# A change to a kernel

A Trainium2 kernel in raw Bass. Each change is traced through the code before it is run; then its result is given, and at the end why.

## The inputs

From the reference program:

~~~python
kernel_name = 'mk_macaron_d1_jaxref_r8_6a0c5b'
_drawn_inputs = setup_inputs
def setup_inputs(seed: int=0):
    np.random.seed(seed)
    _w = jnp.asarray
    def _L0_attn_setup():
        import jax, jax.numpy as jnp
        import numpy as np
        D_MODEL = 128
        NUM_HEADS = 16
        HEAD_DIM = D_MODEL // NUM_HEADS
        key = jax.random.key(seed)
        ks = jax.random.split(key, 9)
        B, S = (2, 256)
        s = 1.0 / np.sqrt(D_MODEL)
        return {'x': jax.random.normal(ks[0], (B, S, D_MODEL), dtype=jnp.float32), 'Wq': jax.random.normal(ks[1], (D_MODEL, D_MODEL), dtype=jnp.float32) * s, 'bq': jnp.zeros((D_MODEL,), dtype=jnp.float32), 'Wk': jax.random.normal(ks[2], (D_MODEL, D_MODEL), dtype=jnp.float32) * s, 'bk': jnp.zeros((D_MODEL,), dtype=jnp.float32), 'Wv': jax.random.normal(ks[3], (D_MODEL, D_MODEL), dtype=jnp.float32) * s, 'bv': jnp.zeros((D_MODEL,), dtype=jnp.float32), 'Wo': jax.random.normal(ks[4], (D_MODEL, D_MODEL), dtype=jnp.float32) * s, 'bo': jnp.zeros((D_MODEL,), dtype=jnp.float32)}
    _L0_attn_in = _L0_attn_setup()
    def _L0_ffn_setup():
        import jax, jax.numpy as jnp
        import numpy as np
        D_MODEL, D_FF, N_EXPERTS, TOP_K = (128, 512, 8, 2)
        BATCH, SEQ = (2, 256)
        key = jax.random.key(seed)
        ks = jax.random.split(key, 10)
        s = 0.02
        return {'x': jax.random.normal(ks[0], (BATCH, SEQ, D_MODEL), jnp.float32), 'Wg': jax.random.normal(ks[1], (D_MODEL, N_EXPERTS), jnp.float32) * s, 'W1': jax.random.normal(ks[2], (N_EXPERTS, D_MODEL, D_FF), jnp.float32) * s, 'b1': jnp.zeros((N_EXPERTS, D_FF), jnp.float32), 'W2': jax.random.normal(ks[3], (N_EXPERTS, D_FF, D_MODEL), jnp.float32) * s, 'b2': jnp.zeros((N_EXPERTS, D_MODEL), jnp.float32), 'Ws1': jax.random.normal(ks[4], (D_MODEL, D_FF), jnp.float32) * s, 'bs1': jnp.zeros((D_FF,), jnp.float32), 'Ws2': jax.random.normal(ks[5], (D_FF, D_MODEL), jnp.float32) * s, 'bs2': jnp.zeros((D_MODEL,), jnp.float32)}
    _L0_ffn_in = _L0_ffn_setup()
    _d = {'L0_attn_x': _L0_attn_in['x'], 'L0_attn_Wq': _L0_attn_in['Wq'], 'L0_attn_bq': _L0_attn_in['bq'], 'L0_attn_Wk': _L0_attn_in['Wk'], 'L0_attn_bk': _L0_attn_in['bk'], 'L0_attn_Wv': _L0_attn_in['Wv'], 'L0_attn_bv': _L0_attn_in['bv'], 'L0_attn_Wo': _L0_attn_in['Wo'], 'L0_attn_bo': _L0_attn_in['bo'], 'L0_ffn_Wg': _L0_ffn_in['Wg'], 'L0_ffn_W1': _L0_ffn_in['W1'], 'L0_ffn_b1': _L0_ffn_in['b1'], 'L0_ffn_W2': _L0_ffn_in['W2'], 'L0_ffn_b2': _L0_ffn_in['b2'], 'L0_ffn_Ws1': _L0_ffn_in['Ws1'], 'L0_ffn_bs1': _L0_ffn_in['bs1'], 'L0_ffn_Ws2': _L0_ffn_in['Ws2'], 'L0_ffn_bs2': _L0_ffn_in['bs2']}
    _x0 = _d['L0_attn_x']
    _d['L0_attn_x'] = jax.random.normal(jax.random.fold_in(jax.random.key(seed), 1), (8, 512, 128), dtype=_x0.dtype)
    del _x0
    return _d
def setup_inputs(seed=0):
    import zlib
    import numpy as np
    out = dict(_drawn_inputs(seed))
    spreads = {'L0_attn_bq': (0.0, 0.724),
     'L0_attn_bk': (0.0, 0.8),
     'L0_attn_bv': (0.0, 0.1),
     'L0_attn_bo': (0.0, 0.1),
     'L0_ffn_b1': (0.0, 0.38),
     'L0_ffn_b2': (0.0, 0.1),
     'L0_ffn_bs1': (0.0, 0.281),
     'L0_ffn_bs2': (0.0, 0.1)}
    factors = {}
    for name, (base, spread) in spreads.items():
        noise = np.random.default_rng([zlib.crc32(name.encode()), seed]).standard_normal(out[name].shape)
        drawn = base * np.exp(spread * noise) if base else spread * noise
        out[name] = jnp.asarray(drawn.astype(out[name].dtype))
    for name, factor in factors.items():
        out[name] = (out[name] * factor).astype(out[name].dtype)
    return out
~~~

## The kernel

This version passes the check below. Parts that the changes do not touch are left out, as marked.

~~~python
from contextlib import ExitStack
import concourse.bass as bass
from concourse import mybir
F32 = mybir.dt.float32
F32R = mybir.dt.float32r
BF16 = mybir.dt.bfloat16
U32 = mybir.dt.uint32
I32 = mybir.dt.int32
ALU = mybir.AluOpType
ACT = mybir.ActivationFunctionType
AX = mybir.AxisListType
P = 128
def wait(eng, sem, value):
    if not isinstance(value, int) or value > 0:
        eng.wait_ge(sem, value)
def exists(k, count):
    return not isinstance(k, int) or 0 <= k < count
def steps(eng, first, last, loop_from, loop_to, body):
    for k in range(first, loop_from):
        body(k, k % 2, k // 2)
    if loop_to > loop_from:
        with eng.Fori(loop_from // 2, loop_to // 2) as i:
            for par in range(2):
                body(i * 2 + par, par, i)
    for k in range(loop_to, last):
        body(k, k % 2, k // 2)
def macaron(nc, x_in, Wq, bq, Wk, bk, Wv, bv, Wo, bo, Wg, W1, b1, W2, b2, Ws1, bs1, Ws2, bs2, out):
    BATCH, SEQ, D = x_in.shape
    E, _, F = W1.shape
    H = 16
    HD = D // H
    SCALE = 1.0 / float(HD) ** 0.5
    TOP = 2
    T = BATCH * SEQ
    NT = T // P
    QT = SEQ // P
    BLK = 512
    SUB = BLK // P
    FC = F // P
    NSH = T // BLK
    NEX = TOP * T // BLK + E
    SLOTS = NEX * BLK
    LOGBLK = BLK.bit_length() - 1
    G = 4
    R = H // G
    RP = P // R
# ... lines 47 to 49 left out
    xs = nc.dram_tensor("sorted_rows", (SLOTS, D), F32, kind="Internal").ap()
    ys = nc.dram_tensor("expert_rows", (SLOTS, D), F32, kind="Internal").ap()
    HK = 3 * HD
    q_dram, k_dram = [[nc.dram_tensor(f"{n}_stacks_{par}", (H, HK, SEQ), F32, kind="Internal").ap()
                       for par in range(2)] for n in ("q", "k")]
    zero_dram = nc.dram_tensor("zeros", (P - R * HK, SEQ), F32, kind="Internal").ap()
    nmax_dram = [nc.dram_tensor(f"neg_max_{g}", (R * 2, QT * P), F32, kind="Internal").ap() for g in range(G)]
    ctx = ExitStack()
    with ctx:
        def sb(name, shape, dt=F32):
            return ctx.enter_context(nc.sbuf_tensor("sb_" + name, shape, dt))
        def sem(name):
            return ctx.enter_context(nc.semaphore(name))
        def sem2(name):
            return [sem(f"{name}_{i}") for i in range(2)]
# ... lines 65 to 67 left out
        iota_e = sb("iota_e", [P, E])
        iota_b = sb("iota_b", [1, NEX])
        neg_half = sb("neg_half", [P, QT])
        ones_row = sb("ones_row", [1, P])
        scan_one = sb("scan_one", [P, E * NT])
        wq = sb("wq", [P, D]); wk = sb("wk", [P, D]); wv = sb("wv", [P, D]); wo = sb("wo", [P, D])
        bq_col = sb("bq_col", [P, 1]); bk_col = sb("bk_col", [P, 1]); bqs_col = sb("bqs_col", [P, 1])
        bv_row = sb("bv_row", [1, D]); bo_row = sb("bo_row", [1, D])
        wg = sb("wg", [P, E]); wg_hi = sb("wg_hi", [P, E], F32R); wg_lo = sb("wg_lo", [P, E], F32R)
        b1_col = sb("b1_col", [P, E * FC]); b2_col = sb("b2_col", [P, E])
        bs1_col = sb("bs1_col", [P, FC]); bs2_col = sb("bs2_col", [P, 1])
        X = sb("X", [P, NT, D])
        xn = sb("xn", [P, NT, D])
        bn = sb("bn", [P, 2, QT, 6]); mv = sb("mv", [P, 2, QT, 2])
        vare = sb("vare", [P, QT]); rstd = sb("rstd", [P, 2, QT])
        xT = sb("xT", [P, 2 * NSH, BLK], F32R)
# ... lines 84 to 104 left out
        picked = sb("picked", [P, 2, QT, 2, D])
        q_st = xb
        k_st = xT[:, :, :].rearrange("p (g r) n -> p g r n", r=R)
        MAX_ROW = R * HK
# ... lines 109 to 111 left out
        RING = 8
        probs = sb("probs", [P, RING, SEQ])
        ctx_raw = sb("ctx_raw", [P, SEQ]); rden = sb("rden", [P, QT, R])
        ctx_n = sb("ctx_n", [P, QT, D]); ctxT = sb("ctxT", [P, SEQ])
        nmax = sb("nmax", [P, 2, R, QT]); nmax_parts = sb("nmax_parts", [P, 2, R, 2, QT])
        nmaxT = sb("nmaxT", [R * 2 * QT, P], F32R)
        bank = ctx.enter_context(nc.psum_tensor("banks", [P, 8, BLK], F32))
# ... lines 119 to 121 left out
        def sems(tag, names):
            return {n: sem(f"{n}_{tag}") for n in names.split()}
        rt, sh, ex = [], [], []
# ... lines 125 to 127 left out
            s["picked"] = sem2(f"picked_{f}")
# ... lines 129 to 133 left out
                    s["loaded"] = sem2(f"loaded_{kind}{f}")
                    s["stored"] = sem2(f"stored_{kind}{f}")
                group.append(s)
        at = sems("att", "init stats mv var rstd xn nmax_parts s_ps s_read st_ps probs pv_ps ctx_raw rden "
                         "nmaxT_ps nmaxT turn_ps turned ctxT_ps ctxT o_ps added v_ps v xT_ps xT q_ps q k_ps k "
                         "q_z k_z q_hi k_hi")
        nmax_out = sem("nmax_out")
# ... lines 141 to 143 left out
        block = ctx.enter_context(nc.Block())
        def alone(eng):
            eng.sem_inc(aside, 1)
        H_BANK, O_BANK, T_BANK, Y_BANK = 0, 4, 6, 7
        L_BANK = T_BANK
# ... lines 149 to 238 left out
        def act_blocks(act, s, f, count, routed):
# ... lines 240 to 274 left out
            if routed:
                act.wait_ge(rt[f]["blk"], 1)
                x_hi(0, 0)
            steps(act, 0, count + 1, 2, count - 2, body)
        def tile(k, j=0):
            return slice(k + j, k + j + 1) if isinstance(k, int) else bass.ds(k + j, 1)
        def dve_stats(dve, s, t, par, n):
            alone(dve)
            for j in range(QT):
                dve.bn_stats(bn[:, par, j, :], X[:, tile(t * QT, j), :].rearrange("p o d -> p (o d)")).then_inc(s["stats"], 1)
            dve.wait_ge(s["stats"], QT * (n + 1))
            wait(dve, s["xn"], QT * (n - 1))
            alone(dve)
            for j in range(QT):
                dve.bn_aggr(mv[:, par, j, :], bn[:, par, j, :]).then_inc(s["mv"], 1)
        def pool_rstd(pool, s, t, par):
            pool.wait_ge(s["mv"], QT * (t + 1))
            wait(pool, s["rstd"], t)
            pool.tensor_scalar(vare[:, :], mv[:, par, :, 1], 1e-5, None, ALU.add).then_inc(s["var"], 1)
            pool.wait_ge(s["var"], t + 1)
            pool.tensor_tensor(rstd[:, par, :], vare[:, :], neg_half[:, :], ALU.pow).then_inc(s["rstd"], 1)
        def dve_norm(dve, s, t, par, to):
            dve.wait_ge(s["rstd"], t + 1)
            for j in range(QT):
                dve.tensor_scalar(xn[:, to + j, :], X[:, tile(t * QT, j), :].rearrange("p o d -> p (o d)"),
                                  mv[:, par, j, 0:1], rstd[:, par, j:j + 1], ALU.subtract, ALU.mult)\
                   .then_inc(s["xn"], 1)
        def dve_route(dve, f):
            s = rt[f]
            if f == 0:
                dve.wait_ge(x_loaded, 16)
            dve_stats(dve, s, 0, 0, 0)
            for t in range(NSH):
                if t + 1 < NSH:
                    dve_stats(dve, s, t + 1, (t + 1) % 2, t + 1)
                dve_norm(dve, s, t, t % 2, SUB * t)
                if t:
                    dve_xT_lo(dve, s, t - 1)
            dve_xT_lo(dve, s, NSH - 1)
            dve.wait_ge(s["logit_ps"], NSH)
            dve.tensor_copy(logits[:, :, :].rearrange("p t e -> p (t e)"), bank[:, L_BANK, 0:NT * E])\
               .then_inc(s["logits"], 1)
# ... lines 317 to 373 left out
        def dve_xT_lo(dve, s, t):
            dve.wait_ge(s["xT_hi"], t + 1)
            dve.tensor_tensor(xT_lo[:, t, :], bank[:, t % 2, :], xT_hi[:, t, :].bitcast(F32), ALU.subtract)\
               .then_inc(s["xT_lo"], 1)
        def dve_blocks(dve, s, count, routed):
            def w1(k, par, half):
                dve.wait_ge(s["loaded"][par], 48 * (half + 1))
                wait(dve, s["h_ps"], FC * (k - 1))
                dve.tensor_copy(w1_hi[:, par, :, :], w1_raw[:, par, :].rearrange("d (p c) -> d c p", c=FC))\
                   .then_inc(s["w1_hi"], 1)
# ... lines 384 to 388 left out
            def x_lo(k, par):
                dve.wait_ge(s["x_hi"], k + 1)
                dve.tensor_tensor(xb_lo[:, par, :], bank[:, T_BANK, :], xb_hi[:, par, :].bitcast(F32), ALU.subtract)\
                   .then_inc(s["x_lo"], 1)
# ... lines 393 to 423 left out
                w1(0, 0, 0)
                x_lo(0, 0)
            steps(dve, 0, count + 2, 2, count - 2, body)
        def dve_combine(dve, s, t, par, half, n):
            dve.wait_ge(s["picked"][par], 16 * 2 * QT * (half + 1))
            for e in range(2):
                for j in range(QT):
                    x = X[:, tile(t * QT, j), :].rearrange("p o d -> p (o d)")
                    if e:
                        dve.wait_ge(s["combined"], 2 * QT * n + j + 1)
                    dve.scalar_tensor_tensor(x, picked[:, par, j, e, :], gate[:, e, tile(t * QT, j)], x,
                                             ALU.mult, ALU.add).then_inc(s["combined"], 1)
            dve.wait_ge(s["combined"], 2 * QT * (n + 1))
        def pool_route(pool, f):
            s = rt[f]
            for t in range(NSH):
                pool_rstd(pool, s, t, t % 2)
# ... lines 441 to 450 left out
            def w1(k, par):
                pool.wait_ge(s["w1_hi"], k + 1)
                pool.tensor_tensor(w1_lo[:, par, :, :], w1_raw[:, par, :].rearrange("d (p c) -> d c p", c=FC),
                                   w1_hi[:, par, :, :].bitcast(F32), ALU.subtract).then_inc(s["w1_lo"], 1)
# ... lines 455 to 481 left out
        def sp_blocks(sp, s, f, count):
# ... lines 483 to 496 left out
            def store(k, par):
# ... lines 498 to 500 left out
                sp.dma_start(ys[rows_k, :].rearrange("(s p) d -> p s d", p=P), y_rows[:, par, :, :])\
                  .then_inc(s["stored"][par], 16)
            def body(k, par, half):
                if exists(k, count):
                    load(k, par, half)
                if exists(k - 4, count):
                    store(k - 4, par)
            sp.wait_ge(rt[f]["blk"], 1)
            sp.wait_ge(rt[f]["scattered"], 16 * 2 * NT)
            steps(sp, 0, count + 4, 4, count, body)
        FIRST_ROUND, ROUNDS = -2, BATCH + 1
        ST_BANK, S_BANK, CTX_BANK, MISC_BANK = 0, 2, 6, 7
        STEPS = G * QT * R
        MISC = {2: ("nmaxT", 0, 1), 6: ("turn", -1, G - 1), 9: ("ctxT", -1, 0), 12: ("v", 1, 0), 15: ("o", -1, 0),
                18: ("nmaxT", 0, 2), 24: ("turn", 0, 0), 34: ("nmaxT", 0, 3), 40: ("turn", 0, 1),
                44: ("xT", 2, 0), 47: ("q", 2, 0), 50: ("nmaxT", 1, 0), 54: ("k", 2, 0), 57: ("turn", 0, 2)}
        READ = {"nmaxT": "nmaxT", "turn": "turned", "ctxT": "ctxT", "o": "added", "v": "v", "xT": "xT", "q": "q", "k": "k"}
        def number(what, b, g):
            return G * b + g + 1 if what in ("nmaxT", "turn") else b + 1
        def present(t, what, db, g):
            return exists(t + db, BATCH)
# ... lines 522 to 530 left out
                what, db, g = MISC[keys[i]]
                if present(u, what, db, g):
                    return what, number(what, u + db, g)
        def entry_ahead(t, s):
            ahead = s + 2 * QT * R
            return t + ahead // STEPS, ahead % STEPS
        def heads(ap, r, rows):
            return ap[RP * r:RP * r + rows]
        def pe_attention(pe):
            def scores(b, pair):
                g, qt, rp = pair // (2 * QT), pair // 2 % QT, pair % 2
                if pair % (2 * QT) == 0:
                    pe.wait_ge(stack_in[g], 16 * (R + 2) * (b + 1))
                wait(pe, at["s_read"], 2 * G * QT * b + pair - 1)
                for i in range(2):
                    r = 2 * rp + i
                    mm = pe.matmul(bank[:, S_BANK + 2 * (pair % 2) + i, :],
                                   q_st[:, g, qt * P:(qt + 1) * P], k_st[:, g, r, :], start=True, stop=True)
                mm.then_inc(at["s_ps"], 1)
            def scores_t(b, s):
                g, kt, r = s // (QT * R), s // R % QT, s % R
                if s % (QT * R) == 0:
                    pe.wait_ge(nmax_in[g], 16 * (b + 1))
                wait(pe, at["probs"], STEPS * b + s - 1)
                pe.matmul(bank[:, ST_BANK + s % 2, :], k_st[:, g, r, kt * P:(kt + 1) * P],
                          q_st[:, g, :], start=True, stop=True).then_inc(at["st_ps"], 1)
            def context(b, par, q):
                g, kt = q // QT, q % QT
                pe.wait_ge(at["probs"], STEPS * b + R * (q + 1))
                if q == 0:
                    pe.wait_ge(at["v"], b + 1)
# ... lines 562 to 567 left out
            def misc(t, par, step):
                what, db, g = MISC[step]
                b = t + db
                before = misc_before(t, step)
                if before:
                    pe.wait_ge(at[READ[before[0]]], before[1])
                o = bank[:, MISC_BANK, :]
                if what == "nmaxT":
                    pe.wait_ge(at["nmax_parts"], 2 * (G * b + g + 1))
                    mm = pe.transpose(o[0:2 * R * QT, 0:P],
                                      nmax_parts[:, g % 2].rearrange("p r h q -> p (r h q)"), ident[:, :])
                elif what == "turn":
                    pe.wait_ge(at["ctx_raw"], G * b + g + 1)
                    for j in range(QT):
                        mm = pe.transpose(o[:, j * P:(j + 1) * P], ctx_raw[:, j * P:(j + 1) * P], ident[:, :])
                elif what == "ctxT":
                    pe.wait_ge(at["turned"], G * (b + 1))
                    for j in range(QT):
                        mm = pe.transpose(o[:, j * P:(j + 1) * P], ctx_n[:, j, :], ident[:, :])
                elif what == "o":
                    pe.wait_ge(at["ctxT"], b + 1)
                    for j in range(QT):
                        pe.matmul(o[:, j * P:(j + 1) * P], ones_row[:, :], bo_row[:, :], start=True, stop=False)
                        mm = pe.matmul(o[:, j * P:(j + 1) * P], ctxT[:, j * P:(j + 1) * P], wo[:, :],
                                       start=False, stop=True)
                elif what == "v":
                    pe.wait_ge(at["xT"], b + 1)
                    for j in range(QT):
                        pe.matmul(o[:, j * P:(j + 1) * P], ones_row[:, :], bv_row[:, :], start=True, stop=False)
                        mm = pe.matmul(o[:, j * P:(j + 1) * P], xnT[:, j * P:(j + 1) * P], wv[:, :],
                                       start=False, stop=True)
                elif what == "xT":
                    pe.wait_ge(at["xn"], QT * (b + 1))
                    for j in range(QT):
                        mm = pe.transpose(o[:, j * P:(j + 1) * P], xn[:, QT * par + j, :], ident[:, :])
                elif what in ("q", "k"):
                    pe.wait_ge(at["xT"], b + 1)
                    mm = pe.matmul(o, (wq if what == "q" else wk)[:, :], xnT[:, :], start=True, stop=True)
                mm.then_inc(at[what + "_ps"], 1)
            def round_(t, par, half):
                for s in range(STEPS):
                    if exists(t, BATCH):
                        scores_t(t, s)
                    ahead, of = entry_ahead(t, s)
                    if s % 2 == 0 and exists(ahead, BATCH):
                        scores(ahead, of // 2)
                    if s == 1 and exists(t - 1, BATCH):
                        context(t - 1, 1 - par, G * QT - 1)
                    if s % R == 1 and s > R and exists(t, BATCH):
                        context(t, par, s // R - 1)
                    if s in MISC and present(t, *MISC[s]):
                        misc(t, par, s)
# ... lines 620 to 622 left out
        LOOP = (2, BATCH - 2)
        QK_PARTS = 2 * 3
        STACK_CONSTS = 1 + R
        def act_attention(act):
            def prob(b, s):
                act.wait_ge(at["st_ps"], STEPS * b + s + 1)
                wait(act, at["pv_ps"], G * QT * b + s // R - 1)
                act.activation(probs[:, s % RING, :], bank[:, ST_BANK + s % 2, :], ACT.Exp).then_inc(at["probs"], 1)
            def context_out(b, g):
                act.wait_ge(at["pv_ps"], QT * (G * b + g + 1))
                wait(act, at["turn_ps"], G * b + g)
                act.activation(ctx_raw[:, :], bank[:, CTX_BANK, :], ACT.Copy).then_inc(at["ctx_raw"], 1)
            def misc(t, par, half, step):
                what, db, g = MISC[step]
                b = t + db
                m = bank[:, MISC_BANK, :]
                act.wait_ge(at[what + "_ps"], number(what, b, g))
                if what == "ctxT":
                    act.activation(ctxT[:, :], m, ACT.Copy).then_inc(at["ctxT"], 1)
                elif what == "v":
                    v_par = 1 - par
                    act.activation(v_st[:, v_par, :, :, 0:HD].rearrange("p k h d -> p (k h) d"),
                                   m.rearrange("p (kh d) -> p kh d", d=HD), ACT.Copy).then_inc(at["v"], 1)
                elif what == "xT":
                    act.activation(xnT[:, :], m, ACT.Copy).then_inc(at["xT"], 1)
                elif what in ("q", "k"):
                    i = 0 if what == "q" else 1
                    act.activation(m, m, ACT.Identity, bias=(bqs_col if what == "q" else bk_col)[:, 0:1],
                                   scale=SCALE if what == "q" else 1.0).then_inc(at[what + "_z"], 1)
                    act.wait_ge(at[what + "_z"], b + 1)
                    wait(act, qk_out, 16 * QK_PARTS * b)
                    act.activation(qk_hi[:, i, :], m, ACT.Copy).then_inc(at[what + "_hi"], 1)
            def round_(t, par, half):
                for s in range(STEPS):
                    if s == 4 and exists(t - 1, BATCH):
                        context_out(t - 1, G - 1)
                    if s % (QT * R) == 4 and s > QT * R and exists(t, BATCH):
                        context_out(t, s // (QT * R) - 1)
                    if exists(t, BATCH):
                        prob(t, s)
                    if s in MISC and MISC[s][0] in ("ctxT", "v", "xT", "q", "k") and present(t, *MISC[s]):
                        misc(t, par, half, s)
            steps(act, FIRST_ROUND, ROUNDS, LOOP[0], LOOP[1], round_)
        def dve_attention(dve):
            def maxima(b, pair):
                g, qt, rp = pair // (2 * QT), pair // 2 % QT, pair % 2
                dve.wait_ge(at["s_ps"], 2 * G * QT * b + pair + 1)
                slot2 = S_BANK + 2 * (pair % 2)
                dve.tensor_reduce(nmax[:, g % 2, 2 * rp:2 * rp + 2, qt], bank[:, slot2:slot2 + 2, :],
                                  AX.X, ALU.max, negate=True).then_inc(at["s_read"], 1)
            def max_parts(b, g):
                n = G * b + g
                hi, lo = nmax_parts[:, g % 2, :, 0, :], nmax_parts[:, g % 2, :, 1, :]
                dve.wait_ge(at["s_read"], 2 * QT * (n + 1))
                wait(dve, at["nmaxT_ps"], n - 1)
                dve.tensor_copy(hi.bitcast(F32R), nmax[:, g % 2, :, :]).then_inc(at["nmax_parts"], 1)
                dve.wait_ge(at["nmax_parts"], 2 * n + 1)
                dve.tensor_tensor(lo.bitcast(F32R), nmax[:, g % 2, :, :], hi, ALU.subtract)\
                   .then_inc(at["nmax_parts"], 1)
            def misc(t, par, half, step):
                what, db, g = MISC[step]
                b = t + db
                m = bank[:, MISC_BANK, :]
                if what == "nmaxT":
                    n = G * b + g
                    dve.wait_ge(at["nmaxT_ps"], n + 1)
                    wait(dve, nmax_out, 16 * n)
                    dve.tensor_copy(nmaxT[:, :], m[0:2 * R * QT, 0:P]).then_inc(at["nmaxT"], 1)
                elif what == "turn":
                    n = G * b + g
                    mv4 = m.rearrange("p (q r c) -> p q r c", r=R, c=RP)
                    dve.wait_ge(at["turn_ps"], n + 1)
                    if g == 0:
                        wait(dve, at["ctxT_ps"], b)
                    dve.reciprocal(rden[:, :, :], mv4[:, :, :, HD]).then_inc(at["rden"], 1)
                    dve.wait_ge(at["rden"], n + 1)
                    dve.tensor_tensor(ctx_n[:, :, g * R * HD:(g + 1) * R * HD].rearrange("p q (r d) -> p q r d", d=HD),
                                      mv4[:, :, :, 0:HD],
                                      rden[:, :, :].unsqueeze(3).to_broadcast([P, QT, R, HD]),
                                      ALU.mult).then_inc(at["turned"], 1)
                elif what == "o":
                    dve.wait_ge(at["o_ps"], b + 1)
                    at_b = slice(b * QT, (b + 1) * QT) if isinstance(b, int) else bass.ds(b * QT, QT)
                    dve.tensor_tensor(X[:, at_b, :], m.rearrange("p (q d) -> p q d", d=D), X[:, at_b, :],
                                      ALU.add).then_inc(at["added"], 1)
                elif what in ("q", "k"):
                    dve.wait_ge(at[what + "_hi"], b + 1)
                    i = 0 if what == "q" else 1
                    dve.tensor_tensor(qk_lo[:, i, :], m, qk_hi[:, i, :].bitcast(F32), ALU.subtract)\
                       .then_inc(at[what], 1)
            def round_(t, par, half):
                for s in range(STEPS):
                    if s == 8 and exists(t + 2, BATCH):
                        dve_combine(dve, rt[0], t + 2, par, half + 1, t + 2)
                        dve_stats(dve, at, t + 2, par, t + 2)
                    if s == 28 and exists(t + 2, BATCH):
                        dve_norm(dve, at, t + 2, par, QT * par)
                    ahead, of = entry_ahead(t, s)
                    if s % 2 == 0 and exists(ahead, BATCH):
                        maxima(ahead, of // 2)
                        if of // 2 % (2 * QT) == 2 * QT - 1:
                            max_parts(ahead, of // (QT * R))
                    if s in MISC and MISC[s][0] in ("nmaxT", "turn", "o", "q", "k") and present(t, *MISC[s]):
                        misc(t, par, half, s)
            steps(dve, FIRST_ROUND, ROUNDS, LOOP[0], LOOP[1], round_)
# ... lines 728 to 730 left out
                    pool_gather(pool, 0, t)
                if t:
                    pool_rstd(pool, at, t - 1, (t - 1) % 2)
        def sp_attention(sp):
            def stack(b, par, g):
                if g == 0:
                    sp.wait_ge(qk_out, 16 * QK_PARTS * (b + 1))
                    alone(sp)
                if not isinstance(b, int) or b > 0:
                    sp.wait_ge(at["st_ps"], STEPS * (b - 1) + QT * R * (g + 1))
                    alone(sp)
                sp.dma_start(q_st[0:MAX_ROW, g, :].bitcast(F32),
                             q_dram[par][R * g:R * (g + 1)].rearrange("r x n -> (r x) n")).then_inc(stack_in[g], 16)
                sp.dma_start(q_st[MAX_ROW:P, g, :].bitcast(F32), zero_dram).then_inc(stack_in[g], 16)
                for r in range(R):
                    sp.dma_start(k_st[HK * r:HK * (r + 1), g, r, :].bitcast(F32), k_dram[par][R * g + r])\
                      .then_inc(stack_in[g], 16)
            def maxima(b, g):
                n = G * b + g
                sp.wait_ge(at["nmaxT"], n + 1)
                alone(sp)
                sp.dma_start(nmax_dram[g].rearrange("a (q p) -> (a q) p", p=P), nmaxT[:, :].bitcast(F32))\
                  .then_inc(nmax_out, 16)
                sp.wait_ge(nmax_out, 16 * (n + 1))
                alone(sp)
                sp.dma_start(q_st[MAX_ROW:MAX_ROW + 2 * R, g, :].bitcast(F32), nmax_dram[g]).then_inc(nmax_in[g], 16)
# ... lines 757 to 763 left out
            def round_(t, par, half):
# ... lines 765 to 771 left out
                if exists(t + 2, BATCH):
                    parts(t + 2, par)
            sp.wait_ge(at["init"], G)
            for r in range(R):
                row = MAX_ROW + 2 * r
# ... lines 777 to 780 left out
        def _(sp):
            sp.dma_start(X[:, :, :], x_rows.rearrange("(t p) d -> p t d", p=P)).then_inc(x_loaded, 16)
            column = lambda v: v.rearrange("(p o) -> p o", o=1)
            row = lambda v: v.rearrange("(o n) -> o n", o=1)
            loads = [(wg[:, :], Wg), (ws1_raw, Ws1), (ws2_raw, Ws2.rearrange("(p c) d -> p (c d)", c=FC)),
                     (bs1_col[:, :], bs1.rearrange("(p c) -> p c", c=FC)), (bs2_col[:, :], column(bs2)),
                     (b1_col[:, :].rearrange("p (e c) -> p e c", c=FC), b1.rearrange("e (p c) -> p e c", c=FC)),
                     (b2_col[:, :], b2.rearrange("e d -> d e")),
                     (wq[:, :], Wq), (wk[:, :], Wk), (wv[:, :], Wv), (wo[:, :], Wo),
                     (bq_col[:, :], column(bq)), (bk_col[:, :], column(bk)), (bv_row[:, :], row(bv)),
                     (bo_row[:, :], row(bo))]
            assert len(loads) == LOADS
            for to, of in loads:
                sp.dma_start(to, of, allow_slow_non_contiguous=True).then_inc(const_in, 16)
            sp.wait_ge(dve_const, 1)
            zero_rows = xs.rearrange("(z p s) d -> z p (s d)", p=P, s=2048 // D)
            for z in range(SLOTS * D // P // 2048):
                sp.dma_start(zero_rows[z], probs[:, 0:4, :].rearrange("p a n -> p (a n)")).then_inc(xs_zero, 16)
            sp.dma_start(zero_dram, probs[MAX_ROW:P, 0, :]).then_inc(stack_const, 16)
            sp_blocks(sp, ex[0], 0, NEX)
            sp_attention(sp)
            sp_blocks(sp, ex[1], 1, NEX)
            for b in range(BATCH):
                sp.wait_ge(rt[1]["combined"], 2 * QT * (b + 1))
                sp.dma_start(out_rows[b * SEQ:(b + 1) * SEQ, :].rearrange("(t p) d -> p t d", p=P),
                             X[:, b * QT:(b + 1) * QT, :]).then_inc(out_done, 16)
            sp.wait_ge(out_done, 16 * BATCH)
        @block.gpsimd
        def _(pool):
            pool.memset(ident[:, :], 0.0).then_inc(pool_const, 1)
            pool.memset(ones_bf[:, :], 1.0).then_inc(pool_const, 1)
            pool.memset(neg_half[:, :], -0.5).then_inc(pool_const, 1)
            pool.iota(iota_e[:, :], [[1, E]], 0, 0, allow_small_or_imprecise_dtypes=True).then_inc(pool_const, 1)
            pool.iota(iota_b[:, :], [[1, NEX]], 0, 0, allow_small_or_imprecise_dtypes=True).then_inc(pool_const, 1)
            pool.wait_ge(pool_const, 5)
            pool.affine_select(out=ident[:, :], in_=ident[:, :], compare_op=ALU.not_equal, fill=1.0,
                               base=0, pattern=[[-1, P]], channel_multiplier=1).then_inc(pool_const, 1)
            pool.affine_select(out=before_bf[:, :], in_=ones_bf[:, :], compare_op=ALU.is_gt, fill=0.0,
                               base=0, pattern=[[1, P]], channel_multiplier=-1).then_inc(pool_const, 1)
            pool_route(pool, 0)
            pool_scatter(pool, 0)
            pool_weights(pool, ex[0], NEX)
            pool_attention(pool)
            pool_route(pool, 1)
            pool_scatter(pool, 1)
            pool_weights(pool, ex[1], NEX)
            for b in range(BATCH):
                pool_gather(pool, 1, b)
        @block.vector
        def _(dve):
            dve.memset(probs[:, 0:4, :], 0.0).then_inc(dve_const, 1)
            dve.memset(scan_one[:, :], 1.0).then_inc(dve_const, 1)
            dve.memset(ones_row[:, :], 1.0).then_inc(dve_const, 1)
            dve.memset(v_st[:, :, :, :, :], 0.0).then_inc(dve_const, 1)
            dve.wait_ge(dve_const, 4)
            dve.memset(v_st[:, :, :, :, HD], 1.0).then_inc(dve_const, 1)
            dve.wait_ge(const_in, 16 * LOADS)
            dve.tensor_copy(wg_hi[:, :], wg[:, :]).then_inc(dve_const, 1)
            dve.tensor_copy(ws1_hi[:, :, :], ws1_raw.rearrange("d (p c) -> d c p", c=FC)).then_inc(dve_const, 1)
            dve.tensor_copy(ws2_hi[:, :, :].rearrange("p c d -> p (c d)"), ws2_raw).then_inc(dve_const, 1)
            dve.tensor_scalar(bqs_col[:, :], bq_col[:, :], SCALE, None, ALU.mult).then_inc(dve_const, 1)
            dve.memset(probs[:, 4, :], 1.0).then_inc(dve_const, 1)
            dve.wait_ge(dve_const, 10)
            dve.tensor_tensor(wg_lo[:, :], wg[:, :], wg_hi[:, :].bitcast(F32), ALU.subtract).then_inc(dve_const, 1)
            dve.tensor_tensor(ws1_lo[:, :, :], ws1_raw.rearrange("d (p c) -> d c p", c=FC),
                              ws1_hi[:, :, :].bitcast(F32), ALU.subtract).then_inc(dve_const, 1)
            dve.tensor_tensor(ws2_lo[:, :, :].rearrange("p c d -> p (c d)"), ws2_raw,
                              ws2_hi[:, :, :].rearrange("p c d -> p (c d)").bitcast(F32), ALU.subtract)\
               .then_inc(dve_const, 1)
            dve.wait_ge(pool_const, 7)
            dve_route(dve, 0)
            dve_blocks(dve, sh[0], NSH, False)
            dve_blocks(dve, ex[0], NEX, True)
            dve_attention(dve)
            dve_route(dve, 1)
            dve_blocks(dve, sh[1], NSH, False)
            dve_blocks(dve, ex[1], NEX, True)
            for b in range(BATCH):
                dve_combine(dve, rt[1], b, b % 2, b // 2, b)
        @block.scalar
        def _(act):
            act.wait_ge(const_in, 16 * LOADS)
            act_route(act, 0)
            act_blocks(act, sh[0], 0, NSH, False)
            act_blocks(act, ex[0], 0, NEX, True)
            act.wait_ge(dve_const, DVE_CONSTS)
            act_attention(act)
            act_route(act, 1)
            act_blocks(act, sh[1], 1, NSH, False)
            act_blocks(act, ex[1], 1, NEX, True)
        @block.tensor
        def _(pe):
            pe.wait_ge(pool_const, 7)
            pe.wait_ge(dve_const, DVE_CONSTS)
            pe_route(pe, 0)
            pe_blocks(pe, sh[0], NSH, False)
            pe_blocks(pe, ex[0], NEX, True)
            pe_attention(pe)
            pe_route(pe, 1)
            pe_blocks(pe, sh[1], NSH, False)
            pe_blocks(pe, ex[1], NEX, True)
LOADS = 15
DVE_CONSTS = 13
_INS = ["L0_attn_x", "L0_attn_Wq", "L0_attn_bq", "L0_attn_Wk", "L0_attn_bk", "L0_attn_Wv", "L0_attn_bv",
        "L0_attn_Wo", "L0_attn_bo", "L0_ffn_Wg", "L0_ffn_W1", "L0_ffn_b1", "L0_ffn_W2", "L0_ffn_b2",
        "L0_ffn_Ws1", "L0_ffn_bs1", "L0_ffn_Ws2", "L0_ffn_bs2"]
def kernel(**inputs):
# ... lines 888 to 893 left out
    for name in _INS:
        a = _np.ascontiguousarray(inputs[name])
        arrays[f"in_{name}_dram"] = a
        args.append(nc.dram_tensor(f"in_{name}_dram", a.shape, _mybir.dt.from_np(a.dtype), kind="ExternalInput").ap())
    shape = inputs["L0_attn_x"].shape
    args.append(nc.dram_tensor("out_0_dram", shape, _mybir.dt.float32, kind="ExternalOutput").ap())
# ... lines 900 to 903 left out
~~~

## The check

Each version is built for the chip and then run in the instruction-level simulator with its race detector on. The run must end, and the outputs must be finite and agree with the reference within bounds. A version can fail by a data race, a semaphore race, a deadlock, NaN or inf, wrong values, a read of memory that it has not written, or a refusal by the build. The simulator fills memory that was never written with NaN and refuses most reads of bytes that still belong to an earlier tile.

## Change 1, to the kernel above

~~~diff
--- before.py
+++ after.py
@@ -68,11 +68,10 @@
         iota_e = sb("iota_e", [P, E])
         iota_b = sb("iota_b", [1, NEX])
         neg_half = sb("neg_half", [P, QT])
-        ones_row = sb("ones_row", [1, P])
         scan_one = sb("scan_one", [P, E * NT])
         wq = sb("wq", [P, D]); wk = sb("wk", [P, D]); wv = sb("wv", [P, D]); wo = sb("wo", [P, D])
         bq_col = sb("bq_col", [P, 1]); bk_col = sb("bk_col", [P, 1]); bqs_col = sb("bqs_col", [P, 1])
-        bv_row = sb("bv_row", [1, D]); bo_row = sb("bo_row", [1, D])
+        bv_col = sb("bv_col", [P, 1]); bo_rows = sb("bo_rows", [P, D])
         wg = sb("wg", [P, E]); wg_hi = sb("wg_hi", [P, E], F32R); wg_lo = sb("wg_lo", [P, E], F32R)
         b1_col = sb("b1_col", [P, E * FC]); b2_col = sb("b2_col", [P, E])
         bs1_col = sb("bs1_col", [P, FC]); bs2_col = sb("bs2_col", [P, 1])
@@ -134,7 +133,7 @@
                     s["loaded"] = sem2(f"loaded_{kind}{f}")
                     s["stored"] = sem2(f"stored_{kind}{f}")
                 group.append(s)
-        at = sems("att", "init stats mv var rstd xn nmax_parts s_ps s_read st_ps probs pv_ps ctx_raw rden "
+        at = sems("att", "init biased stats mv var rstd xn nmax_parts s_ps s_read st_ps probs pv_ps ctx_raw rden "
                          "nmaxT_ps nmaxT turn_ps turned ctxT_ps ctxT o_ps added v_ps v xT_ps xT q_ps q k_ps k "
                          "q_z k_z q_hi k_hi")
         nmax_out = sem("nmax_out")
@@ -278,10 +277,12 @@
             steps(act, 0, count + 1, 2, count - 2, body)
         def tile(k, j=0):
             return slice(k + j, k + j + 1) if isinstance(k, int) else bass.ds(k + j, 1)
-        def dve_stats(dve, s, t, par, n):
-            alone(dve)
-            for j in range(QT):
-                dve.bn_stats(bn[:, par, j, :], X[:, tile(t * QT, j), :].rearrange("p o d -> p (o d)")).then_inc(s["stats"], 1)
+        def dve_stats(dve, s, t, par, n, j):
+            if j == 0:
+                alone(dve)
+            dve.bn_stats(bn[:, par, j, :], X[:, tile(t * QT, j), :].rearrange("p o d -> p (o d)"))\
+               .then_inc(s["stats"], 1)
+        def dve_aggregate(dve, s, par, n):
             dve.wait_ge(s["stats"], QT * (n + 1))
             wait(dve, s["xn"], QT * (n - 1))
             alone(dve)
@@ -293,22 +294,25 @@
             pool.tensor_scalar(vare[:, :], mv[:, par, :, 1], 1e-5, None, ALU.add).then_inc(s["var"], 1)
             pool.wait_ge(s["var"], t + 1)
             pool.tensor_tensor(rstd[:, par, :], vare[:, :], neg_half[:, :], ALU.pow).then_inc(s["rstd"], 1)
-        def dve_norm(dve, s, t, par, to):
-            dve.wait_ge(s["rstd"], t + 1)
-            for j in range(QT):
-                dve.tensor_scalar(xn[:, to + j, :], X[:, tile(t * QT, j), :].rearrange("p o d -> p (o d)"),
-                                  mv[:, par, j, 0:1], rstd[:, par, j:j + 1], ALU.subtract, ALU.mult)\
-                   .then_inc(s["xn"], 1)
+        def dve_norm(dve, s, t, par, to, j):
+            if j == 0:
+                dve.wait_ge(s["rstd"], t + 1)
+            dve.tensor_scalar(xn[:, to + j, :], X[:, tile(t * QT, j), :].rearrange("p o d -> p (o d)"),
+                              mv[:, par, j, 0:1], rstd[:, par, j:j + 1], ALU.subtract, ALU.mult)\
+               .then_inc(s["xn"], 1)
         def dve_route(dve, f):
             s = rt[f]
             if f == 0:
                 dve.wait_ge(x_loaded, 16)
-            dve_stats(dve, s, 0, 0, 0)
-            for t in range(NSH):
+            for t in range(-1, NSH):
                 if t + 1 < NSH:
-                    dve_stats(dve, s, t + 1, (t + 1) % 2, t + 1)
-                dve_norm(dve, s, t, t % 2, SUB * t)
-                if t:
+                    for j in range(QT):
+                        dve_stats(dve, s, t + 1, (t + 1) % 2, t + 1, j)
+                    dve_aggregate(dve, s, (t + 1) % 2, t + 1)
+                if t >= 0:
+                    for j in range(QT):
+                        dve_norm(dve, s, t, t % 2, SUB * t, j)
+                if t > 0:
                     dve_xT_lo(dve, s, t - 1)
             dve_xT_lo(dve, s, NSH - 1)
             dve.wait_ge(s["logit_ps"], NSH)
@@ -424,16 +428,17 @@
                 w1(0, 0, 0)
                 x_lo(0, 0)
             steps(dve, 0, count + 2, 2, count - 2, body)
-        def dve_combine(dve, s, t, par, half, n):
-            dve.wait_ge(s["picked"][par], 16 * 2 * QT * (half + 1))
-            for e in range(2):
-                for j in range(QT):
-                    x = X[:, tile(t * QT, j), :].rearrange("p o d -> p (o d)")
-                    if e:
-                        dve.wait_ge(s["combined"], 2 * QT * n + j + 1)
-                    dve.scalar_tensor_tensor(x, picked[:, par, j, e, :], gate[:, e, tile(t * QT, j)], x,
-                                             ALU.mult, ALU.add).then_inc(s["combined"], 1)
-            dve.wait_ge(s["combined"], 2 * QT * (n + 1))
+        def dve_combine(dve, s, t, par, half, n, i):
+            e, j = i // QT, i % QT
+            if i == 0:
+                dve.wait_ge(s["picked"][par], 16 * 2 * QT * (half + 1))
+            x = X[:, tile(t * QT, j), :].rearrange("p o d -> p (o d)")
+            if e:
+                dve.wait_ge(s["combined"], 2 * QT * n + j + 1)
+            dve.scalar_tensor_tensor(x, picked[:, par, j, e, :], gate[:, e, tile(t * QT, j)], x,
+                                     ALU.mult, ALU.add).then_inc(s["combined"], 1)
+            if i == 2 * QT - 1:
+                dve.wait_ge(s["combined"], 2 * QT * (n + 1))
         def pool_route(pool, f):
             s = rt[f]
             for t in range(NSH):
@@ -511,9 +516,10 @@
         FIRST_ROUND, ROUNDS = -2, BATCH + 1
         ST_BANK, S_BANK, CTX_BANK, MISC_BANK = 0, 2, 6, 7
         STEPS = G * QT * R
-        MISC = {2: ("nmaxT", 0, 1), 6: ("turn", -1, G - 1), 9: ("ctxT", -1, 0), 12: ("v", 1, 0), 15: ("o", -1, 0),
-                18: ("nmaxT", 0, 2), 24: ("turn", 0, 0), 34: ("nmaxT", 0, 3), 40: ("turn", 0, 1),
-                44: ("xT", 2, 0), 47: ("q", 2, 0), 50: ("nmaxT", 1, 0), 54: ("k", 2, 0), 57: ("turn", 0, 2)}
+        MISC = {6: ("nmaxT", 0, 1), 10: ("turn", -1, G - 1), 14: ("ctxT", -1, 0), 18: ("o", -1, 0),
+                22: ("nmaxT", 0, 2), 26: ("turn", 0, 0), 30: ("v", 1, 0), 34: ("xT", 2, 0),
+                38: ("nmaxT", 0, 3), 42: ("turn", 0, 1), 46: ("q", 2, 0), 50: ("k", 2, 0),
+                54: ("nmaxT", 1, 0), 58: ("turn", 0, 2)}
         READ = {"nmaxT": "nmaxT", "turn": "turned", "ctxT": "ctxT", "o": "added", "v": "v", "xT": "xT", "q": "q", "k": "k"}
         def number(what, b, g):
             return G * b + g + 1 if what in ("nmaxT", "turn") else b + 1
@@ -531,22 +537,22 @@
                 what, db, g = MISC[keys[i]]
                 if present(u, what, db, g):
                     return what, number(what, u + db, g)
-        def entry_ahead(t, s):
-            ahead = s + 2 * QT * R
+        def entry_ahead(t, j):
+            ahead = j + 2 * QT * R
             return t + ahead // STEPS, ahead % STEPS
         def heads(ap, r, rows):
             return ap[RP * r:RP * r + rows]
         def pe_attention(pe):
-            def scores(b, pair):
-                g, qt, rp = pair // (2 * QT), pair // 2 % QT, pair % 2
-                if pair % (2 * QT) == 0:
+            def scores(b, j):
+                g, qt, r = j // (QT * R), j // R % QT, j % R
+                if j % (QT * R) == 0:
                     pe.wait_ge(stack_in[g], 16 * (R + 2) * (b + 1))
-                wait(pe, at["s_read"], 2 * G * QT * b + pair - 1)
-                for i in range(2):
-                    r = 2 * rp + i
-                    mm = pe.matmul(bank[:, S_BANK + 2 * (pair % 2) + i, :],
-                                   q_st[:, g, qt * P:(qt + 1) * P], k_st[:, g, r, :], start=True, stop=True)
-                mm.then_inc(at["s_ps"], 1)
+                if j % 2 == 0:
+                    wait(pe, at["s_read"], STEPS // 2 * b + j // 2 - 1)
+                mm = pe.matmul(bank[:, S_BANK + j % 4, :], q_st[:, g, qt * P:(qt + 1) * P], k_st[:, g, r, :],
+                               start=True, stop=True)
+                if j % 2:
+                    mm.then_inc(at["s_ps"], 1)
             def scores_t(b, s):
                 g, kt, r = s // (QT * R), s // R % QT, s % R
                 if s % (QT * R) == 0:
@@ -587,15 +593,13 @@
                 elif what == "o":
                     pe.wait_ge(at["ctxT"], b + 1)
                     for j in range(QT):
-                        pe.matmul(o[:, j * P:(j + 1) * P], ones_row[:, :], bo_row[:, :], start=True, stop=False)
                         mm = pe.matmul(o[:, j * P:(j + 1) * P], ctxT[:, j * P:(j + 1) * P], wo[:, :],
-                                       start=False, stop=True)
+                                       start=True, stop=True)
                 elif what == "v":
                     pe.wait_ge(at["xT"], b + 1)
                     for j in range(QT):
-                        pe.matmul(o[:, j * P:(j + 1) * P], ones_row[:, :], bv_row[:, :], start=True, stop=False)
                         mm = pe.matmul(o[:, j * P:(j + 1) * P], xnT[:, j * P:(j + 1) * P], wv[:, :],
-                                       start=False, stop=True)
+                                       start=True, stop=True)
                 elif what == "xT":
                     pe.wait_ge(at["xn"], QT * (b + 1))
                     for j in range(QT):
@@ -608,9 +612,10 @@
                 for s in range(STEPS):
                     if exists(t, BATCH):
                         scores_t(t, s)
-                    ahead, of = entry_ahead(t, s)
-                    if s % 2 == 0 and exists(ahead, BATCH):
-                        scores(ahead, of // 2)
+                    for j in {0: (s - 1,), 1: (), 2: (s - 2,), 3: (s - 3, s - 2)}[s % 4]:
+                        ahead, of = entry_ahead(t, j)
+                        if exists(ahead, BATCH):
+                            scores(ahead, of)
                     if s == 1 and exists(t - 1, BATCH):
                         context(t - 1, 1 - par, G * QT - 1)
                     if s % R == 1 and s > R and exists(t, BATCH):
@@ -638,7 +643,7 @@
                 m = bank[:, MISC_BANK, :]
                 act.wait_ge(at[what + "_ps"], number(what, b, g))
                 if what == "ctxT":
-                    act.activation(ctxT[:, :], m, ACT.Copy).then_inc(at["ctxT"], 1)
+                    act.activation(ctxT[:, :], m, ACT.Identity, bias=bv_col[:, 0:1]).then_inc(at["ctxT"], 1)
                 elif what == "v":
                     v_par = 1 - par
                     act.activation(v_st[:, v_par, :, :, 0:HD].rearrange("p k h d -> p (k h) d"),
@@ -664,11 +669,11 @@
                         misc(t, par, half, s)
             steps(act, FIRST_ROUND, ROUNDS, LOOP[0], LOOP[1], round_)
         def dve_attention(dve):
-            def maxima(b, pair):
-                g, qt, rp = pair // (2 * QT), pair // 2 % QT, pair % 2
-                dve.wait_ge(at["s_ps"], 2 * G * QT * b + pair + 1)
-                slot2 = S_BANK + 2 * (pair % 2)
-                dve.tensor_reduce(nmax[:, g % 2, 2 * rp:2 * rp + 2, qt], bank[:, slot2:slot2 + 2, :],
+            def maxima(b, j):
+                g, qt, r = j // (QT * R), j // R % QT, j % R
+                dve.wait_ge(at["s_ps"], STEPS // 2 * b + j // 2 + 1)
+                slot2 = S_BANK + j % 4 - 1
+                dve.tensor_reduce(nmax[:, g % 2, r - 1:r + 1, qt], bank[:, slot2:slot2 + 2, :],
                                   AX.X, ALU.max, negate=True).then_inc(at["s_read"], 1)
             def max_parts(b, g):
                 n = G * b + g
@@ -701,6 +706,7 @@
                                       rden[:, :, :].unsqueeze(3).to_broadcast([P, QT, R, HD]),
                                       ALU.mult).then_inc(at["turned"], 1)
                 elif what == "o":
+                    dve.wait_ge(at["biased"], b + 1)
                     dve.wait_ge(at["o_ps"], b + 1)
                     at_b = slice(b * QT, (b + 1) * QT) if isinstance(b, int) else bass.ds(b * QT, QT)
                     dve.tensor_tensor(X[:, at_b, :], m.rearrange("p (q d) -> p q d", d=D), X[:, at_b, :],
@@ -712,16 +718,22 @@
                        .then_inc(at[what], 1)
             def round_(t, par, half):
                 for s in range(STEPS):
-                    if s == 8 and exists(t + 2, BATCH):
-                        dve_combine(dve, rt[0], t + 2, par, half + 1, t + 2)
-                        dve_stats(dve, at, t + 2, par, t + 2)
-                    if s == 28 and exists(t + 2, BATCH):
-                        dve_norm(dve, at, t + 2, par, QT * par)
-                    ahead, of = entry_ahead(t, s)
-                    if s % 2 == 0 and exists(ahead, BATCH):
-                        maxima(ahead, of // 2)
-                        if of // 2 % (2 * QT) == 2 * QT - 1:
-                            max_parts(ahead, of // (QT * R))
+                    if exists(t + 2, BATCH):
+                        if s % 2 and s < 4 * QT:
+                            dve_combine(dve, rt[0], t + 2, par, half + 1, t + 2, s // 2)
+                        if s % 2 and 4 * QT < s < 6 * QT:
+                            dve_stats(dve, at, t + 2, par, t + 2, s // 2 - 2 * QT)
+                        if s == 6 * QT + 1:
+                            dve_aggregate(dve, at, par, t + 2)
+                        if 28 <= s < 28 + QT:
+                            dve_norm(dve, at, t + 2, par, QT * par, s - 28)
+                    if s % 4 in (0, 3):
+                        j = s - 1 if s % 4 == 0 else s - 2
+                        ahead, of = entry_ahead(t, j)
+                        if exists(ahead, BATCH):
+                            maxima(ahead, of)
+                            if of % (QT * R) == QT * R - 1:
+                                max_parts(ahead, of // (QT * R))
                     if s in MISC and MISC[s][0] in ("nmaxT", "turn", "o", "q", "k") and present(t, *MISC[s]):
                         misc(t, par, half, s)
             steps(dve, FIRST_ROUND, ROUNDS, LOOP[0], LOOP[1], round_)
@@ -731,6 +743,10 @@
                     pool_gather(pool, 0, t)
                 if t:
                     pool_rstd(pool, at, t - 1, (t - 1) % 2)
+                    x = X[:, QT * (t - 1):QT * t, :]
+                    pool.wait_ge(at["xn"], QT * t)
+                    pool.tensor_tensor(x, x, bo_rows[:, :].unsqueeze(1).to_broadcast([P, QT, D]), ALU.add)\
+                        .then_inc(at["biased"], 1)
         def sp_attention(sp):
             def stack(b, par, g):
                 if g == 0:
@@ -781,14 +797,13 @@
         def _(sp):
             sp.dma_start(X[:, :, :], x_rows.rearrange("(t p) d -> p t d", p=P)).then_inc(x_loaded, 16)
             column = lambda v: v.rearrange("(p o) -> p o", o=1)
-            row = lambda v: v.rearrange("(o n) -> o n", o=1)
             loads = [(wg[:, :], Wg), (ws1_raw, Ws1), (ws2_raw, Ws2.rearrange("(p c) d -> p (c d)", c=FC)),
                      (bs1_col[:, :], bs1.rearrange("(p c) -> p c", c=FC)), (bs2_col[:, :], column(bs2)),
                      (b1_col[:, :].rearrange("p (e c) -> p e c", c=FC), b1.rearrange("e (p c) -> p e c", c=FC)),
                      (b2_col[:, :], b2.rearrange("e d -> d e")),
                      (wq[:, :], Wq), (wk[:, :], Wk), (wv[:, :], Wv), (wo[:, :], Wo),
-                     (bq_col[:, :], column(bq)), (bk_col[:, :], column(bk)), (bv_row[:, :], row(bv)),
-                     (bo_row[:, :], row(bo))]
+                     (bq_col[:, :], column(bq)), (bk_col[:, :], column(bk)), (bv_col[:, :], column(bv)),
+                     (bo_rows[:, :], bo.unsqueeze(0).to_broadcast([P, D]))]
             assert len(loads) == LOADS
             for to, of in loads:
                 sp.dma_start(to, of, allow_slow_non_contiguous=True).then_inc(const_in, 16)
@@ -830,9 +845,8 @@
         def _(dve):
             dve.memset(probs[:, 0:4, :], 0.0).then_inc(dve_const, 1)
             dve.memset(scan_one[:, :], 1.0).then_inc(dve_const, 1)
-            dve.memset(ones_row[:, :], 1.0).then_inc(dve_const, 1)
             dve.memset(v_st[:, :, :, :, :], 0.0).then_inc(dve_const, 1)
-            dve.wait_ge(dve_const, 4)
+            dve.wait_ge(dve_const, 3)
             dve.memset(v_st[:, :, :, :, HD], 1.0).then_inc(dve_const, 1)
             dve.wait_ge(const_in, 16 * LOADS)
             dve.tensor_copy(wg_hi[:, :], wg[:, :]).then_inc(dve_const, 1)
@@ -840,7 +854,7 @@
             dve.tensor_copy(ws2_hi[:, :, :].rearrange("p c d -> p (c d)"), ws2_raw).then_inc(dve_const, 1)
             dve.tensor_scalar(bqs_col[:, :], bq_col[:, :], SCALE, None, ALU.mult).then_inc(dve_const, 1)
             dve.memset(probs[:, 4, :], 1.0).then_inc(dve_const, 1)
-            dve.wait_ge(dve_const, 10)
+            dve.wait_ge(dve_const, 9)
             dve.tensor_tensor(wg_lo[:, :], wg[:, :], wg_hi[:, :].bitcast(F32), ALU.subtract).then_inc(dve_const, 1)
             dve.tensor_tensor(ws1_lo[:, :, :], ws1_raw.rearrange("d (p c) -> d c p", c=FC),
                               ws1_hi[:, :, :].bitcast(F32), ALU.subtract).then_inc(dve_const, 1)
@@ -856,7 +870,8 @@
             dve_blocks(dve, sh[1], NSH, False)
             dve_blocks(dve, ex[1], NEX, True)
             for b in range(BATCH):
-                dve_combine(dve, rt[1], b, b % 2, b // 2, b)
+                for i in range(2 * QT):
+                    dve_combine(dve, rt[1], b, b % 2, b // 2, b, i)
         @block.scalar
         def _(act):
             act.wait_ge(const_in, 16 * LOADS)
@@ -880,7 +895,7 @@
             pe_blocks(pe, sh[1], NSH, False)
             pe_blocks(pe, ex[1], NEX, True)
 LOADS = 15
-DVE_CONSTS = 13
+DVE_CONSTS = 12
 _INS = ["L0_attn_x", "L0_attn_Wq", "L0_attn_bq", "L0_attn_Wk", "L0_attn_bk", "L0_attn_Wv", "L0_attn_bv",
         "L0_attn_Wo", "L0_attn_bo", "L0_ffn_Wg", "L0_ffn_W1", "L0_ffn_b1", "L0_ffn_W2", "L0_ffn_b2",
         "L0_ffn_Ws1", "L0_ffn_bs1", "L0_ffn_Ws2", "L0_ffn_bs2"]
~~~

### Trace

1. The diff in its order:
- `ones_row`, `bv_row`, `bo_row` go; `bv_col` [P,1] and `bo_rows` [P,D] come.
- Semaphore `biased` is added.
- `dve_stats`, `dve_norm` and `dve_combine` are split per tile; `dve_aggregate` is separated; `dve_route` starts at t=-1.
- The MISC steps on bank 7 move.
- `entry_ahead` and `scores` work per matmul on banks 2 to 5, with `s_read` and `s_ps` handled at alternate entries.
- The "o" and "v" matmuls lose their bias matmul.
- The PE round uses a table of j values.
- ACT adds `bv_col` at ctxT.
- DVE `maxima` is indexed by entry; "o" waits on `biased`.
- The DVE round spreads combine, stats, aggregate and norm.
- Pool adds `bo_rows` into X.
- Loads change; `DVE_CONSTS` goes from 13 to 12 and the inner waits drop to 3 and 9.

2. Constants. Is 12 right? Before the first wait there are three memsets (probs, scan_one, v_st). Then come v_st's ones column (4), wg_hi (5), ws1_hi (6), ws2_hi (7), bqs_col (8), probs row (9) and three subtractions (12). The loads list still has 15 entries. Both numbers agree.

3. Bias of v. Softmax weights sum to 1 after division by the ones column, so adding bv to the context equals adding it to v. After transposition the feature index lies on partitions, where `bv_col` is [P,1]. The bank holds ctx_n transposed, so `bias=bv_col[:, 0:1]` meets the right axis. ACT waits for `const_in` first. Values hold.

4. `route` loop. For t=-1: stats 0, aggregate 0. For t=0: stats 1, aggregate 1, norm 0. For t=1: stats 2, norm 1, xT_lo 0. For t=7: norm 7, xT_lo 6; then xT_lo 7 follows. This is the old order exactly.

5. DVE attention spread, QT=4. Combine runs at s=1,3,...,15 with i=0..7; stats at 17,19,21,23 with j=0..3; aggregate at 25; norm at 28..31. Can a stats read of X precede the combine writes? i=7 ends with `dve.wait_ge(s["combined"], 2 * QT * (n + 1))`, so it cannot.

6. Pool bias. For t=1 it touches X tiles 0..3 after `pool.wait_ge(at["xn"], QT * t)`, that is xn>=4, reached by norm of batch 0. Combine and stats of that batch are ordered before the norm by `combined` and by stats -> mv -> rstd. DVE's "o" add waits `biased` >= b+1. Could Pool and DVE block each other? Norm of batch t-1 needs rstd of batch t-1, issued just before the wait, and gather t is already issued. Gather t+1 is needed only two DVE rounds after that norm. The operands are SBUF, legal for GpSimd. `pool_gather` is left out in part; nothing printed closes a cycle.

7. MISC order. Round t: v (b=t+1) at 30 reads `xnT` before xT (b=t+2) overwrites it at 34; q and k at 46 and 50 follow xT. ctxT at 14 follows turn g=3 at 10, and context for the last q is issued at s=1. nmaxT g=1 at 6 needs entries up to 31 of the same batch; entry 31 is j=-1, issued at s=0. nmaxT g=2 at 22 needs entry 47, j=15, at s=16. nmaxT g=3 at 38 needs j=31, at s=32. nmaxT of g=0 for batch t+1 at 54 needs j=47, at s=48. All come in time, provided each j is really issued.

8. Is every j issued? The table is `{0: (s - 1,), 1: (), 2: (s - 2,), 3: (s - 3, s - 2)}`. By hand: s=2 gives j=0; s=3 gives j=0 and 1; s=4 gives j=3. s=6 gives 4; s=7 gives 4 and 5; s=8 gives 7. s=62 gives 60; s=63 gives 60 and 61; the next round's s=0 gives j=-1, the former 63. So entries with j%4==0 are issued twice, and those with j%4==2 never.

9. What does the missing entry do to values? `of % 4 == 2` is head r=2 of the group, whose scores should fill bank 2+2=4. DVE `maxima` at s%4==0 still reads banks 4 and 5 (`slot2 = S_BANK + j % 4 - 1` = 4 for j%4==3). Bank 4 then holds leftovers of the expert phase (`O_BANK` is 4). The maximum is only a shift of the exponent, and it cancels against the ones-column denominator, so moderate finite leftovers could give right outputs. Wrong values are thus not certain from this.

10. What does it do to ordering? The `s_read` wait stands under `if j % 2 == 0`. The odd entry of a pair relies on its even neighbour having waited. For pair p odd (banks 4 and 5) the even neighbour is exactly the one never issued, so `scores` for j%4==3 writes bank 5 with no wait for its own pair.
In round t=-1, batch 0: s=34 issues entry 0, s=35 entries 0 and 1 (s_ps=1), s=36 entry 3 into bank 5 (s_ps=2). DVE reads banks 4 and 5 for pair 1 after s_ps>=2. PE s=38 issues entry 4 with wait `s_read` >= 0+2-1=1, which covers pair 0 only; s=39 repeats that wait and issues entry 5. s=40 issues entry 7 into bank 5. Pair 1's read needs `s_read` >= 2, and no wait for 2 precedes it.

11. Could another wait order it? In round -1 there is no `scores_t` and no context for batch -1. The xT transpose at 34 waits on xn, from norms at DVE steps 28..31, before the pair 1 read. misc at 46 comes after s=40. `stack_in[g]` is waited only at entry 0 of each group. `misc_before` is partly unseen but applies to misc steps only, and none lies between 36 and 40. So PE's write of bank 5 and DVE's `tensor_reduce` of bank 5 stay unordered. The Trainium skill's PSUM page says TensorE writing a bank that VectorE reads in the same quadrant is a collision that the hardware does not arbitrate.

12. Repeated entry 0: both writes to bank 2 precede the entry 1 increment, and the `s_read` wait covers the pair that used banks 2 and 3. This closes without a race.

13. Weighing. The rest of the rewrite holds together: constants, bias placement, `biased`, DVE spreading. The j table drops one matmul in four and, with it, the only `s_read` wait protecting banks 4 and 5. The unordered write to bank 5 appears in round -1, before any output is formed. Wrong values rank second, since the lost maximum is only a shift. The forecast is a data race on PSUM.

Verdict before the run: it fails with a data race (chance of passing: 4 in 100).

### Result

The version failed with a data race.

~~~text
PsumBankConflict: PSUM bank conflict (core 0): PE WRITE(banks) and the earlier DVE READ(banks) both use PSUM bank 5, partitions 0-31, and nothing orders them: the earlier instruction is DVE instruction #489 and engine PE is only synchronized with DVE instructions through #488.
Prior Instruction I-2636 : DVE TensorReduce wait:S[s_ps_att]>=2 out=[dt.float32@sb_nmax_set+8:[[32, 128], [4, 2]]] in=[dt.float32@banks_set+2048:[[4096, 128], [512, 2], [1, 512]]] op=AluOpType.max axis=AxisListType.X negate=True  update:S[s_read_att]++1
Current Instruction I-8456 :  PE Matmult out=[dt.float32@banks_set+2560:[[4096, 128], [1, 512]]] in=[dt.float32r@sb_xT_set+1536:[[8192, 128], [1, 512]], dt.float32r@sb_xb_set+128:[[2048, 128], [1, 128]]] start_tensor_calc=True stop_tensor_calc=True tile_size=(128, 128) tile_position=(0, 0)  update:S[s_ps_att]++1
~~~

## Trying a fix

Steps 8 and 10 found this fault: DVE instruction #489, the bank 4 and 5 maximum waiting for `s_ps_att` >= 2, is unordered before PE's bank 5 write. Entry 3 of the table must name `s - 2, s - 1`, restoring the missing head and its `s_read` wait.

~~~diff
--- before.py
+++ after.py
@@ -613,5 +613,5 @@
                     if exists(t, BATCH):
                         scores_t(t, s)
-                    for j in {0: (s - 1,), 1: (), 2: (s - 2,), 3: (s - 3, s - 2)}[s % 4]:
+                    for j in {0: (s - 1,), 1: (), 2: (s - 2,), 3: (s - 2, s - 1)}[s % 4]:
                         ahead, of = entry_ahead(t, j)
                         if exists(ahead, BATCH):
~~~

Each four steps now issue j%4 of 0, 1, 2 and 3 once, in order. Entry 6 at s=39 in round -1 waits for `s_read` >= 2, posted by DVE at s=36, so the bank 5 write of entry 7 follows that read without a cycle. Counts of `s_ps` are unchanged. The remaining risk is a hidden fault in the moved MISC steps, the Pool bias add or left-out lines; the printed waits support them. Chance of passing: 90 in 100.

The patched version passed the check.

The run confirms that the one changed entry of the table clears the race, and the moved `MISC` steps, the Pool bias add and the DVE spreading pass with it; the patched version was not run on a chip. The patch cures the fault: it restores the missing matmuls and their waits, adds no further order and gives up no part of the change. A wait at odd entries alone would leave head r=2 unissued.

## Why change 1 failed

The Trainium skill's PSUM page gives the deciding rule: hardware does not arbitrate a TensorE write and a VectorE read of one bank and quadrant; it raises an error, and colliding reads mostly return wrong data. A run on the chip can be harmed. Before the change, `scores` waited for `s_read` once per pair, ahead of both matmuls, so no half of a pair could be issued without the wait.

The trace in hindsight. The forecast before the first run was right, and steps 8 and 10 decided it. Step 11 has one false phrase: misc steps, "none lies between 36 and 40". `MISC` has key 38, `("nmaxT", 0, 3)`; it adds no wait in round -1 because `present` tests `exists(-1, BATCH)`, which is false. The conclusion stands.

Step 9's stale maximum from bank 4 is a second effect of the same line; the patched version does not have it. Whether it alone would spoil the values was not run. Step 6 left `pool_gather` partly unseen; the patched version's pass supports its finding of no cycle in the simulator.

To carry over. When a loop body is split into single entries dispatched by a residue table, list the entries issued over one full period, and check that each occurs once. Then check that any wait carried by only some entries still precedes every write it guards.
